# A change to a kernel

A Trainium2 kernel in raw Bass. Each change is traced through the code before it is run; then its result is given, and at the end why.

## The inputs

The reference program's inputs, by name, type and shape:

~~~text
L0_attn_X: float32 [4, 1024, 128]
L0_attn_Wq: float32 [128, 1024]
L0_attn_Wk: float32 [128, 1024]
L0_attn_Wv: float32 [128, 1024]
L0_attn_Wpost: float32 [1024, 128]
L0_ffn_router_w: float32 [8, 128]
L0_ffn_w1: float32 [8, 128, 256]
L0_ffn_w2: float32 [8, 256, 128]
L0_c: float32 [4, 128]
L0_wmod: float32 [128, 768]
L1_attn_Wq: float32 [128, 128]
L1_attn_Wk: float32 [128, 128]
L1_attn_Wv: float32 [128, 128]
L1_attn_Wo: float32 [128, 128]
L1_ffn_gate_w: float32 [8, 128]
L1_ffn_w1: float32 [8, 128, 128]
L1_ffn_b1: float32 [8, 128]
L1_ffn_w2: float32 [8, 128, 128]
L1_ffn_b2: float32 [8, 128]
L1_ffn_w3: float32 [8, 128, 128]
L1_ffn_b3: float32 [8, 128]
L1_ffn_sw1: float32 [256, 128]
L1_ffn_sw2: float32 [256, 128]
L1_ffn_sw3: float32 [128, 256]
L1_c: float32 [4, 128]
L1_wmod: float32 [128, 768]
L2_attn_wq: float32 [128, 32]
L2_attn_bq: float32 [32]
L2_attn_wqc: float32 [32, 0]
L2_attn_bqc: float32 [0]
L2_attn_wqr: float32 [128, 128]
L2_attn_bqr: float32 [128]
L2_attn_wkv: float32 [128, 32]
L2_attn_bkv: float32 [32]
L2_attn_wkr: float32 [128, 128]
L2_attn_bkr: float32 [128]
L2_attn_wkc: float32 [32, 0]
L2_attn_bkc: float32 [0]
L2_attn_wv: float32 [32, 128]
L2_attn_bv: float32 [128]
L2_attn_wo: float32 [128, 128]
L2_attn_bo: float32 [128]
L2_ffn_ln_gamma: float32 [128]
L2_ffn_ln_beta: float32 [128]
L2_ffn_abel_w: float32 [128, 128]
L2_ffn_abel_b: float32 [128]
L2_ffn_moe_gate_w: float32 [128, 8]
L2_ffn_moe_gate_b: float32 [8]
L2_ffn_ew1: float32 [8, 128, 256]
L2_ffn_eb1: float32 [8, 256]
L2_ffn_ew2: float32 [8, 256, 128]
L2_ffn_eb2: float32 [8, 128]
L2_ffn_gens: float32 [3, 128, 128]
L2_ffn_gc_w: float32 [256, 1]
L2_ffn_gc_b: float32 [1]
L2_c: float32 [4, 128]
L2_wmod: float32 [128, 768]
L3_attn_Wq_w: float32 [128, 128]
L3_attn_Wq_b: float32 [128]
L3_attn_Wk_w: float32 [128, 128]
L3_attn_Wk_b: float32 [128]
L3_attn_Wv_w: float32 [128, 128]
L3_attn_Wv_b: float32 [128]
L3_attn_Wo_w: float32 [128, 128]
L3_attn_Wo_b: float32 [128]
L3_attn_Ww_w: float32 [16, 128]
L3_attn_Ww_b: float32 [16]
L3_attn_Wr_w: float32 [16, 128]
L3_attn_Wr_b: float32 [16]
L3_ffn_gate_w: float32 [8, 128]
L3_ffn_gate_b: float32 [8]
L3_ffn_w1: float32 [8, 512, 128]
L3_ffn_b1: float32 [8, 512]
L3_ffn_w2: float32 [8, 128, 512]
L3_ffn_b2: float32 [8, 128]
L3_c: float32 [4, 128]
L3_wmod: float32 [128, 768]
~~~

## The kernel

This version passes the check below. Parts that the changes do not touch are left out, as marked.

~~~python
from contextlib import ExitStack
import concourse.bass as bass
from concourse import mybir
F32 = mybir.dt.float32
F32R = mybir.dt.float32r
BF16 = mybir.dt.bfloat16
I32 = mybir.dt.int32
U32 = mybir.dt.uint32
ALU = mybir.AluOpType
ACT = mybir.ActivationFunctionType
AX = mybir.AxisListType.X
P = 128
BATCH = 4
SEQ = 1024
TILES = SEQ // P
NT = BATCH * TILES
TOK = BATCH * SEQ
# ... lines 18 to 80 left out
def residual(nc, t, sem, name, store=None):
# ... lines 82 to 84 left out
    half = TILES // 2
    with nc.Block() as block:
        @block.tensor
        def _(pe):
            for c in range(NCH):
                if c >= 4:
                    pe.wait_ge(s_add, c - 3)
                for i in range(half):
                    mm = pe.transpose(t.PS[:, c % 4, i * P:(i + 1) * P],
                                      t.YT[:, (c * half + i) * P:(c * half + i + 1) * P], t.ident[:])
                mm.then_inc(s_tr, 1)
        @block.vector
        def _(dve):
            for c in range(NCH):
                dve.wait_ge(s_tr, c + 1)
                x = t.X[:, c * half:(c + 1) * half, :]
# ... lines 101 to 110 left out
def norm_transpose(nc, t, sem, name, layer, shift, scale):
# ... lines 112 to 118 left out
    half = TILES // 2
    with ExitStack() as ctx:
# ... lines 121 to 124 left out
        with nc.Block() as block:
# ... lines 126 to 168 left out
            def _(act):
# ... lines 170 to 176 left out
                for c in range(NCH):
                    act.wait_ge(s_tr, c + 1)
                    b = c // 2
                    act.activation(t.HT[:, c * CH:(c + 1) * CH], t.PS[:, c % 4, :], ACT.Identity,
                                   bias=t.MOD[:, layer, shift, b:b + 1],
                                   scale=t.MOD[:, layer, scale, b:b + 1]).then_inc(s_ht, 1)
            @block.tensor
            def _(pe):
                for c in range(NCH):
# ... lines 186 to 188 left out
                    for i in range(half):
                        mm = pe.transpose(t.PS[:, c % 4, i * P:(i + 1) * P], xc[:, c * half + i, :], t.ident[:])
# ... lines 191 to 193 left out
def route(nc, t, sem, name, src, router, bias, kind):
# ... lines 195 to 200 left out
    shape = [P, NT, EXPERTS]
    with ExitStack() as ctx:
        def sb(n, s, dt=F32):
            return ctx.enter_context(nc.sbuf_tensor(f"{name}_{n}", s, dt))
        lg, rest = sb("lg", shape), sb("rest", shape)
        top, first, second = sb("top", shape), sb("first", shape), sb("second", shape)
# ... lines 207 to 212 left out
        with nc.Block() as block:
# ... lines 214 to 225 left out
            def _(act):
# ... lines 227 to 232 left out
                for b in range(BATCH):
                    act.wait_ge(s_tr, b + 1)
                    act.activation(t.GT[0:GATE_ROWS, b * SEQ:(b + 1) * SEQ], gt_ps[b][0:GATE_ROWS, 0:SEQ],
                                   ACT.Copy).then_inc(s_gt, 1)
            @block.vector
            def _(dve):
# ... lines 239 to 270 left out
                done(dve.tensor_tensor(second[:], places, bcast(wheref[:, :, 1], EXPERTS), ALU.is_equal))
# ... lines 272 to 274 left out
                else:
                    if kind == TOP2_SOFTMAX:
# ... lines 277 to 281 left out
                        done(dve.tensor_tensor(rest[:], second[:], bcast(total[:], EXPERTS), ALU.mult))
                        done(dve.tensor_tensor(w[:], w[:], rest[:], ALU.add))
                    done(dve.tensor_tensor(first[:], first[:], second[:], ALU.add))
# ... lines 285 to 292 left out
def experts(nc, t, sem, name, src, acc, hid, w1_d, w2_d, b1_d, b2_d, act_fn, gate_at):
# ... lines 294 to 306 left out
    with ExitStack() as ctx:
        def sb(n, s, dt=F32):
            return ctx.enter_context(nc.sbuf_tensor(f"{name}_{n}", s, dt))
# ... lines 310 to 320 left out
        with nc.Block() as block:
            @block.sync
            def _(sp):
# ... lines 324 to 331 left out
                with sp.Fori(0, EXPERTS // 2 - 1) as i:
# ... lines 333 to 338 left out
            def _(pe):
# ... lines 340 to 364 left out
                with pe.Fori(0, EXPERTS // 2) as i:
# ... lines 366 to 374 left out
            def _(act):
                act.sem_inc(s_g, 2)
                with act.Fori(0, EXPERTS // 2) as i:
                    for u in range(units):
                        k = u // NCH
                        for part in range(parts):
# ... lines 381 to 392 left out
                            if part == 0:
                                act.wait_ge(s_gp, i * units + u + 1)
                                act.wait_ge(s_t, i * units + u + 1)
                                act.activation(gate[:, u % 2], g_ps[u % 2], ACT.Copy).then_inc(s_g, 1)
            @block.vector
            def _(dve):
# ... lines 399 to 416 left out
                with dve.Fori(0, EXPERTS // 2) as i:
# ... lines 418 to 425 left out
            def _(pool):
                pool.memset(acc[:], 0.0).then_inc(s_a, 2)
                with pool.Fori(0, EXPERTS // 2) as i:
# ... lines 429 to 434 left out
def gate_in_place(nc, t, sem, name, layer, gate):
    s = sem(f"{name}_gate_applied")
    with nc.Block() as block:
        @block.vector
        def _(dve):
            for b in range(BATCH):
                y = t.YT[:, b * SEQ:(b + 1) * SEQ]
                dve.tensor_scalar(y, y, t.MOD[:, layer, gate, b:b + 1], None, ALU.mult).then_inc(s, 1)
            dve.wait_ge(s, BATCH)
def open_gates(nc, t, sem, name, d, ctx, router, bias=None):
# ... lines 445 to 466 left out
def ffn0(nc, t, sem, d):
    with ExitStack() as ctx:
        router, _ = open_gates(nc, t, sem, "f0", d, ctx, d["L0_router"])
        route(nc, t, sem, "f0", t.HT, router, None, TOP2_SOFTMAX)
        experts(nc, t, sem, "f0", t.HT, t.YT, 2 * P, d["L0_w1"], d["L0_w2"], None, None, None, 0)
        gate_in_place(nc, t, sem, "f0", 0, GATE_B)
def ffn3(nc, t, sem, d):
    with ExitStack() as ctx:
        router, bias = open_gates(nc, t, sem, "f3", d, ctx, d["L3_router"], d["L3_router_b"])
        route(nc, t, sem, "f3", t.HT, router, bias, TOP1)
        experts(nc, t, sem, "f3", t.HT, t.YT, 4 * P, d["L3_w1"], d["L3_w2"], d["L3_b1"], d["L3_b2"],
                ACT.Relu, EXPERTS)
        gate_in_place(nc, t, sem, "f3", 3, GATE_B)
def glu_experts(nc, t, sem, name, src, acc, w_d, b_d):
# ... lines 481 to 491 left out
    with ExitStack() as ctx:
        def sb(n, s, dt=F32):
            return ctx.enter_context(nc.sbuf_tensor(f"{name}_{n}", s, dt))
# ... lines 495 to 501 left out
        with nc.Block() as block:
            @block.sync
            def _(sp):
# ... lines 505 to 509 left out
                with sp.Fori(0, EXPERTS // 2 - 1) as i:
# ... lines 511 to 515 left out
            def _(pe):
# ... lines 517 to 537 left out
                with pe.Fori(0, EXPERTS // 2) as i:
# ... lines 539 to 547 left out
            def _(act):
                act.sem_inc(s_g, 1)
                act.sem_inc(s_h, 2)
                with act.Fori(0, EXPERTS // 2) as i:
                    def gates(u):
                        act.wait_ge(s_gp, i * units + u + 1)
                        act.wait_ge(s_x3, i * units + u + 1)
                        act.activation(gate[:, u % 2], g_ps, ACT.Copy).then_inc(s_g, 1)
# ... lines 556 to 564 left out
            def _(dve):
# ... lines 566 to 568 left out
                with dve.Fori(0, EXPERTS // 2) as i:
# ... lines 570 to 596 left out
            def _(pool):
                pool.memset(acc[:], 0.0).then_inc(s_a, 2)
                with pool.Fori(0, EXPERTS // 2) as i:
# ... lines 600 to 611 left out
        def sb(n, s, dt=F32):
            return ctx.enter_context(nc.sbuf_tensor(f"{name}_{n}", s, dt))
# ... lines 614 to 667 left out
def ffn1(nc, t, sem, d):
    with ExitStack() as ctx:
        router, _ = open_gates(nc, t, sem, "f1", d, ctx, d["L1_router"])
        route(nc, t, sem, "f1", t.HT, router, None, SOFTMAX_TOP2)
        glu_experts(nc, t, sem, "f1", t.HT, t.YT, d["L1_w"], d["L1_b"])
        shared_expert(nc, t, sem, "f1", t.HT, t.YT, d)
# ... lines 674 to 678 left out
def matrix_exponentials(nc, t, sem, d):
    s_in, s_v, s_mm = sem("expm_loaded"), sem("expm_vector_steps"), sem("expm_products")
    s_sq = sem("expm_squarings")
    FIRST = 22
    shape = [P, 2 * ROTATIONS, P]
    with ExitStack() as ctx:
        def sb(n, s, dt=F32):
            return ctx.enter_context(nc.sbuf_tensor(f"expm_{n}", s, dt))
# ... lines 687 to 689 left out
        ones = sb("ones", [P, P])
# ... lines 691 to 695 left out
        with nc.Block() as block:
            @block.sync
            def _(sp):
                sp.dma_start(b1[:], d["L2_gens"]).then_inc(s_in, 16)
                sp.dma_start(table[:], d["expm_table"]).then_inc(s_in, 16)
            @block.tensor
            def _(pe):
# ... lines 703 to 709 left out
                for m in range(ROTATIONS):
                    last = pe.matmul(ps[:, m, :], ones[:], a[:, 2 * m, :], start=True, stop=True)
# ... lines 712 to 720 left out
                with pe.Fori(0, SQUARINGS) as k:
# ... lines 722 to 728 left out
            def _(dve):
# ... lines 730 to 735 left out
                dve.wait_ge(s_in, 32)
                done(dve.memset(ones[:], 1.0))
# ... lines 738 to 766 left out
                with dve.Fori(0, SQUARINGS) as k:
# ... lines 768 to 782 left out
def norm_features(nc, t, sem, xn, d):
    s_in, s_one = sem("n2_loaded"), sem("n2_ones_ready")
    s_mean, s_c, s_sq = sem("n2_means"), sem("n2_centred"), sem("n2_squares")
    s_var, s_v, s_sd, s_xn = sem("n2_variances"), sem("n2_vector_steps"), sem("n2_deviation"), sem("n2_normalised")
    with ExitStack() as ctx:
        def sb(n, s, dt=F32):
            return ctx.enter_context(nc.sbuf_tensor(f"n2_{n}", s, dt))
        affine, ones = sb("affine", [P, 2]), sb("ones", [P, P])
# ... lines 791 to 793 left out
        with nc.Block() as block:
            @block.sync
            def _(sp):
                sp.dma_start(affine[:], d["L2_norm"]).then_inc(s_in, 16)
            @block.tensor
            def _(pe):
                def variances(c):
# ... lines 801 to 803 left out
                    pe.matmul(var_ps[c % 2], ones[:], sq[:, c % 2], start=True, stop=True).then_inc(s_var, 1)
                pe.wait_ge(s_one, 1)
                for c in range(NCH):
                    if c >= 2:
                        pe.wait_ge(s_c, c - 1)
                    pe.matmul(mean_ps[c % 2], ones[:], t.HT[:, c * CH:(c + 1) * CH],
# ... lines 810 to 827 left out
            def _(dve):
# ... lines 829 to 838 left out
                dve.memset(ones[:], 1.0 / P).then_inc(s_one, 1)
                dve.wait_ge(s_in, 16)
# ... lines 841 to 858 left out
def mix(nc, t, sem, xn, d):
    s_in, s_w = sem("m2_loaded"), sem("m2_mix_weights_ready")
    s_p, s_a, s_m = sem("m2_products"), sem("m2_abel_ready"), sem("m2_moe_ready")
    s_z, s_g, s_v = sem("m2_mix_logits"), sem("m2_mix_gates"), sem("m2_vector_steps")
    with ExitStack() as ctx:
        def sb(n, s, dt=F32):
            return ctx.enter_context(nc.sbuf_tensor(f"m2_{n}", s, dt))
# ... lines 866 to 868 left out
        with nc.Block() as block:
            @block.sync
            def _(sp):
                sp.dma_start(wa[:], d["L2_abel_w"]).then_inc(s_in, 16)
                sp.dma_start(ba[:], d["L2_abel_b"]).then_inc(s_in, 16)
                sp.dma_start(mw[:], d["L2_mix_w"]).then_inc(s_in, 16)
                sp.dma_start(mb[:], d["L2_mix_b"].broadcast_to((P, 1))).then_inc(s_in, 16)
            @block.tensor
            def _(pe):
# ... lines 878 to 884 left out
                pe.wait_ge(s_in, 64)
                pe.wait_ge(s_w, 1)
                for c in range(NCH):
# ... lines 888 to 892 left out
                    pe.matmul(t.PS[:, 2 + c % 2, :], t.C[:], t.YT[:, part], start=True, stop=True).then_inc(s_p, 1)
# ... lines 894 to 897 left out
            def _(act):
# ... lines 899 to 903 left out
                act.wait_ge(s_in, 64)
# ... lines 905 to 913 left out
            def _(dve):
                dve.wait_ge(s_in, 64)
# ... lines 916 to 920 left out
                for c in range(NCH):
# ... lines 922 to 936 left out
                    dve.tensor_tensor(t.YT[:, part], moe[:, k], abel[:, k], ALU.add).then_inc(s_v, 1)
def ffn2(nc, t, sem, d):
    with ExitStack() as ctx:
# ... lines 940 to 945 left out
        experts(nc, t, sem, "f2", xn, t.YT, 2 * P, d["L2_w1"], d["L2_w2"], d["L2_b1"], d["L2_b2"], ACT.Gelu, 0)
        mix(nc, t, sem, xn, d)
        gate_in_place(nc, t, sem, "f2", 2, GATE_B)
HEADS = 16
HD = P // HEADS
def attention3(nc, t, sem, d):
    Q, K, V, W, R = 0, P, 2 * P, 3 * P, 3 * P + HEADS
    COLS = 3 * P + 2 * HEADS
    s_in, s_p, s_qkv = sem("a3_loaded"), sem("a3_projected"), sem("a3_biased")
# ... lines 955 to 957 left out
    with ExitStack() as ctx:
        def sb(n, s, dt=F32):
            return ctx.enter_context(nc.sbuf_tensor(f"a3_{n}", s, dt))
# ... lines 961 to 969 left out
        with nc.Block() as block:
            @block.sync
            def _(sp):
                sp.dma_start(w[:], d["L3_qkvwr"]).then_inc(s_in, 16)
                sp.dma_start(bias[:], d["L3_qkvwr_b"].broadcast_to((P, COLS))).then_inc(s_in, 16)
                sp.dma_start(wo[:], d["L3_wo"]).then_inc(s_in, 16)
                sp.dma_start(bo[:], d["L3_bo"]).then_inc(s_in, 16)
            @block.tensor
            def _(pe):
                pe.wait_ge(s_in, 64)
# ... lines 980 to 984 left out
                for s in range(BATCH):
                    pe.wait_ge(s_o, s + 1)
                    for half in range(2):
                        c = 2 * s + half
                        if c >= 2:
                            pe.wait_ge(s_ot, c - 1)
                        for i in range(4):
                            j = 4 * half + i
                            mm = pe.transpose(t.PS[:, 4 + half, i * P:(i + 1) * P],
                                              o[:, s % 2, j * P:(j + 1) * P], t.ident[:])
                        mm.then_inc(s_tr, 1)
                    for half in range(2):
                        c = 2 * s + half
# ... lines 998 to 1000 left out
                        pe.matmul(t.PS[:, 6 + half, :], wo[:], ot[:, c * CH:(c + 1) * CH], start=True,
                                  stop=True).then_inc(s_y, 1)
            @block.scalar
            def _(act):
# ... lines 1005 to 1007 left out
                for c in range(NCH):
                    act.wait_ge(s_tr, c + 1)
                    act.activation(ot[:, c * CH:(c + 1) * CH], t.PS[:, 4 + c % 2, :], ACT.Copy).then_inc(s_ot, 1)
            @block.vector
            def _(dve):
# ... lines 1013 to 1020 left out
                dve.wait_ge(s_in, 64)
# ... lines 1022 to 1025 left out
                for half, buf in ((0, prod), (1, sv)):
                    tl = slice(half * NT // 2, (half + 1) * NT // 2)
                    sq = buf[:].rearrange("p a b -> p (a b)").rearrange("p (i f) -> p i f", f=2 * P)
                    dve.tensor_tensor(sq, qkv[:, tl, Q:V], qkv[:, tl, Q:V], ALU.mult).then_inc(s_s, 1)
                for half, buf in ((0, prod), (1, sv)):
                    tl = slice(half * NT // 2, (half + 1) * NT // 2)
                    sq = buf[:].rearrange("p a b -> p (a b)").rearrange("p (i f) -> p i f", f=2 * P)
                    dve.wait_ge(s_s, half + 1)
# ... lines 1034 to 1056 left out
                def gated(c):
                    dve.wait_ge(s_y, c + 1)
                    dve.tensor_scalar(t.YT[:, c * CH:(c + 1) * CH], t.PS[:, 6 + c % 2, :], bo[:, 0:1],
# ... lines 1060 to 1092 left out
def causal_attention(nc, t, sem, name, layer, w_d, rows, rope_d, bias_d, down_d, scale):
    J, GROUPS = 4, HEADS // 4
    NS = 8 * J
    KEYS = [7, 8]
    groups = []
    for c in range(2):
        for kt in range(KEYS[c]):
            many = {4: 1, 3: 1, 2: 2, 1: 4}[4 - first_query(c, kt)]
            groups += [(c, kt, tuple(range(j, j + many))) for j in range(0, J, many)]
    NG, NG0 = len(groups), sum(g[0] == 0 for g in groups)
    assert NG % 2 == 0 and NG0 % 2 == 0
    KT = sum(KEYS)
    s_in, s_cst, s_cv = sem(f"{name}_loaded"), sem(f"{name}_values_cleared"), sem(f"{name}_constants")
    s_pj, s_pv0 = sem(f"{name}_projected"), sem(f"{name}_values_projected")
    s_a, s_d = sem(f"{name}_batch_scalar_steps"), sem(f"{name}_batch_vector_steps")
# ... lines 1108 to 1114 stand in the diff
    s_T = sem(f"{name}_blocks_transposed")
    s_ed, s_ea = sem(f"{name}_blocks_by_vector"), sem(f"{name}_blocks_by_scalar")
    s_pv = sem(f"{name}_values_weighted")
    s_at = sem(f"{name}_heads_copied")
    s_att = sem(f"{name}_heads_transposed")
    s_rc, s_o = sem(f"{name}_sums_inverted"), sem(f"{name}_heads_normalised")
    s_ot, s_oc, s_y = sem(f"{name}_rows_transposed"), sem(f"{name}_rows_copied"), sem(f"{name}_output")
    s_yt = sem(f"{name}_gated")
    s_bt = sem(f"{name}_batch_stages")
    s_r, s_g = sem(f"{name}_rotary_products"), sem(f"{name}_gelu")
    biased = bias_d is not None
    with ExitStack() as ctx:
        def sb(n, s, dt=F32):
            return ctx.enter_context(nc.sbuf_tensor(f"{name}_{n}", s, dt))
        w, rope = sb("w", [P, 6, P]), sb("rope", [P, 2, SEQ])
# ... lines 1130 to 1138 stand in the diff
        qs, ks = sb("qs", [P, J, SEQ], F32R), sb("ks", [P, SEQ], F32R)
        probs = [[sb(f"p{c}_{i}", [P, J, (2 * i + c + 1) * P]) for i in range(4)] for c in range(2)]
        nmax = sb("nmax", [P, NS])
        blk = sb("blk", [P, 2 * J * CH])
        turned = blk[:, 2 * CH:4 * CH].rearrange("p (r f) -> p r f", r=2)
        latent = blk[0:32, 4 * CH:6 * CH]
        oT = blk[:, 0:2 * CH]
        at, rec = sb("at", [P, CH]), sb("rec", [P, 4, J])
        o = sb("o", [P, TILES, P])
        vT = o[:].rearrange("p i f -> p (i f)")
        score_ps = [t.PS[:, 2 * k:2 * k + 2, :].rearrange("p b f -> p (b f)") for k in range(2)]
        blk_ps = [t.PS[:, 4 + k, :] for k in range(2)]
        at_ps, tr_ps = t.PS[:, 6, :], t.PS[:, 7, :]
# ... lines 1152 to 1159 left out
        def half(c, tiles_behind):
            out = []
            for n, (u, kt, heads) in enumerate(groups):
                if u == c:
                    out.append(("T", n))
                    if heads[-1] == J - 1:
                        x = kt + (KEYS[0] if c else 0)
                        if kt or c:
                            out.append(("W", x - 1))
                        if c and kt == 0:
                            out.append(("N", 0))
                        if c and kt == 1:
                            out.append(("H", 0))
                    for _ in range(tiles_behind(n - NG0 * c)):
# ... lines 1174 to 1180 stand in the diff
        with nc.Block() as block:
            @block.sync
            def _(sp):
# ... lines 1184 to 1203 stand in the diff
                        pool.wait_ge(s_st, it + 1)
                        pool.tensor_copy(pick[:], picks[:, bass.ds(g, 1)].rearrange("p a k f -> p (a k) f")).then_inc(s_pool, 1)
                        pool.wait_ge(s_vt, b + 1)
                        pool.wait_ge(s_pv, it * KT + 3)
                        pool.tensor_copy(vst[:, :, :, 0:HD],
                                         vb[:, :, bass.ds(g * J * HD, J * HD)].rearrange("p i (j e) -> p i j e", e=HD)).then_inc(s_pool, 1)
            @block.tensor
# ... lines 1211 to 1217 stand in the diff
                        pe.wait_ge(s_P, b * GROUPS * NS + 2)
                        for r in range(2):
                            if c:
                                pe.wait_ge(s_d, b * 8 + 2 * r + 2)
                            for k in range(2):
                                mm = pe.matmul(t.PS[:, 2 * r + k, :], w[:, 2 * r + k, :], x, start=True, stop=True)
                            mm.then_inc(s_pj, 1)
                    for c in range(2):
                        x = t.HT[:, bass.ds(b * SEQ + c * CH, CH)]
                        pe.wait_ge(s_o, b * GROUPS * 2 + 1)
                        if biased:
                            pe.sem_inc(s_bt, 1)
# ... lines 1230 to 1232 left out
                    if biased:
# ... lines 1234 to 1245 left out
                    def stacks(it):
                        pe.wait_ge(s_pool, it * 2 + 1)
                        pe.wait_ge(s_P, it * NS + 2)
                        for r in range(2):
                            for c in range(2):
                                pe.matmul(t.PS[:, 2 * r + c, :], pick[:, 2 * r, :], high[:, r, c * CH:(c + 1) * CH],
                                          start=True, stop=False)
                                mm = pe.matmul(t.PS[:, 2 * r + c, :], pick[:, 2 * r + 1, :],
                                               low[:, r, c * CH:(c + 1) * CH], start=False, stop=True)
                        mm.then_inc(s_st, 1)
                    def score(it, c, n):
                        i, q, j = tile_of(c, n)
# ... lines 1258 to 1265 stand in the diff
                            pe.matmul(score_ps[N % 2][:, k0:k1], qs[:, j, q * P:(q + 1) * P], ks[:, k0:k1],
                                      start=True, stop=(k1 < width))
                        pe.matmul(score_ps[N % 2][:, q * P:width], ident_bf[:], mask[:], start=False,
                                  stop=True).then_inc(s_S, 1)
                    def transpose_group(it, n):
                        c, kt, heads = groups[n]
                        if kt == 0:
                            pe.wait_ge(s_P, it * NS + 4 * J * c + 4 * heads[-1] + 6)
                        pe.wait_ge(s_ea if n % 2 else s_ed, it * (NG // 2) + n // 2 + 1)
                        i0 = first_query(c, kt)
                        for m, j in enumerate(heads):
                            for i in range(i0, 4):
# ... lines 1278 to 1306 left out
                    def step(it, more):
                        for c, order in enumerate((first, second)):
                            for what, n in order:
                                if what == "T":
                                    transpose_group(it, n)
                                elif what == "W":
                                    weigh(it, n)
                                elif what == "H":
                                    heads_back(it, n)
                                elif what == "S" and c == 0:
                                    score(it, 1, n)
                                elif what == "S" and more:
                                    score(it + 1, 0, n)
                                elif what == "N" and more:
                                    stacks(it + 1)
                    stacks(b * GROUPS)
                    for n in range(4 * J):
                        score(b * GROUPS, 0, n)
                    with pe.Fori(0, GROUPS - 1) as g:
                        step(b * GROUPS + g, True)
                    step(b * GROUPS + GROUPS - 1, False)
                    for c in range(2):
                        pe.wait_ge(s_o, (b + 1) * GROUPS * 2 + 1)
# ... lines 1330 to 1338 left out
            def _(act):
                act.sem_inc(s_ea, 1)
                act.wait_ge(s_in, LOADED)
                with act.Fori(0, BATCH) as b:
                    for c in range(2):
                        part = slice(c * CH, (c + 1) * CH)
                        for r in range(2):
                            if biased:
# ... lines 1347 to 1350 left out
                                act.wait_ge(s_d, b * 8 + 4 * c + 2 * r + 1)
                            act.activation(high[:, r, part], rot[:, r], ACT.Copy, scale=scale if r == 0 else 1.0).then_inc(s_a, 1)
                    if biased:
                        for c in range(2):
                            act.wait_ge(s_pv0, b * 4 + c + 1)
                            act.activation(latent[:, c * CH:(c + 1) * CH], t.PS[0:32, 6 + c, :], ACT.Gelu,
                                           bias=bd[:, 0:1]).then_inc(s_a, 1)
                    for c in range(2):
                        act.wait_ge(s_pv0, b * (4 if biased else 2) + (2 if biased else 0) + c + 1)
                        a = act.activation(vT[:, c * CH:(c + 1) * CH], t.PS[:, 6 + c, :],
                                           ACT.Identity if biased else ACT.Copy,
                                           **({"bias": bias[:, 4:5]} if biased else {}))
                        a.then_inc(s_a, 1)
# ... lines 1364 to 1373 stand in the diff
                        if n == 0:
                            act.wait_ge(s_T, it * NG + (NG if c else NG0))
                        act.wait_ge(s_mx, it * NS + N + 1)
                        act.activation(probs[c][i][:, j, :], score_ps[N % 2][:, 0:(q + 1) * P], ACT.Exp,
                                       bias=nmax[:, N:N + 1]).then_inc(s_P, 1)
                    def copy_group(it, n):
                        c, kt, heads = groups[n]
                        x = kt + KEYS[0] * c
                        base, before = place(x)
                        size = (4 - first_query(c, kt)) * P
                        act.wait_ge(s_T, NG + it * NG + n + 1)
                        act.wait_ge(s_pv, it * KT + before + 4)
                        act.activation(blk[:, base + heads[0] * size:base + (heads[-1] + 1) * size],
                                       blk_ps[1][:, 0:len(heads) * size], ACT.Copy).then_inc(s_ea, 1)
                    def step(it, more):
                        for c, order in enumerate((first, second)):
                            for what, n in order:
                                if what == "T" and n % 2:
                                    copy_group(it, n)
                                elif what == "S" and c == 0:
                                    exponentiate(it, 1, n)
                                elif what == "S" and more:
                                    exponentiate(it + 1, 0, n)
                                elif what == "N" and more:
                                    stacks(it + 1)
                    stacks(b * GROUPS)
                    for n in range(4 * J):
                        exponentiate(b * GROUPS, 0, n)
                    with act.Fori(0, GROUPS - 1) as g:
                        step(b * GROUPS + g, True)
                    step(b * GROUPS + GROUPS - 1, False)
                    for c in range(2):
                        act.wait_ge(s_ot, b * 4 + 2 + c + 1)
                        act.activation(oT[:, c * CH:(c + 1) * CH], t.PS[:, 6 + c, :], ACT.Copy).then_inc(s_oc, 1)
            @block.vector
            def _(dve):
                dve.sem_inc(s_st, 1)
                dve.sem_inc(s_S, 1)
                dve.sem_inc(s_P, 2)
                dve.sem_inc(s_T, NG)
                dve.sem_inc(s_ed, 1)
                dve.sem_inc(s_pv, 3)
                dve.sem_inc(s_at, 1)
# ... lines 1417 to 1425 stand in the diff
                        for r in range(2):
                            x_ps, r_ps = t.PS[:, 2 * r, :], t.PS[:, 2 * r + 1, :]
                            dve.wait_ge(s_pj, b * 4 + 2 * c + r + 1)
                            if c:
                                dve.wait_ge(s_a, b * NA + r + 1)
                            if biased:
                                dve.scalar_tensor_tensor(rot[:, r], x_ps, bias[:, 2 * r:2 * r + 1], rope[:, 0, part],
                                                         ALU.add, ALU.mult).then_inc(s_r, 1)
                                dve.scalar_tensor_tensor(turned[:, r], r_ps, bias[:, 2 * r + 1:2 * r + 2], rope[:, 1, part],
                                                         ALU.add, ALU.mult).then_inc(s_r, 1)
                            else:
                                dve.tensor_tensor(rot[:, r], x_ps, rope[:, 0, part], ALU.mult).then_inc(s_r, 1)
                                dve.tensor_tensor(turned[:, r], r_ps, rope[:, 1, part], ALU.mult).then_inc(s_r, 1)
                            dve.wait_ge(s_r, b * 8 + 4 * c + 2 * r + 2)
                            dve.tensor_tensor(rot[:, r], rot[:, r], turned[:, r], ALU.add).then_inc(s_d, 1)
                            dve.wait_ge(s_d, b * 8 + 4 * c + 2 * r + 1)
                            dve.wait_ge(s_a, b * NA + 2 * c + r + 1)
                            dve.scalar_tensor_tensor(low[:, r, part], rot[:, r], scale if r == 0 else 1.0,
                                                     high[:, r, part].bitcast(F32), ALU.mult, ALU.subtract).then_inc(s_d, 1)
                    for c in range(2):
# ... lines 1446 to 1456 stand in the diff
                        dve.wait_ge(s_S, 1 + it * NS + N + 1)
                        dve.tensor_reduce(nmax[:, N:N + 1], score_ps[N % 2][:, 0:(q + 1) * P], AX, ALU.max,
                                          negate=True).then_inc(s_mx, 1)
                    def copy_group(it, n):
                        c, kt, heads = groups[n]
                        x = kt + KEYS[0] * c
                        base, before = place(x)
                        size = (4 - first_query(c, kt)) * P
                        dve.wait_ge(s_T, NG + it * NG + n + 1)
                        dve.wait_ge(s_pv, it * KT + before + 4)
                        dve.tensor_copy(blk[:, base + heads[0] * size:base + (heads[-1] + 1) * size],
                                        blk_ps[0][:, 0:len(heads) * size]).then_inc(s_ed, 1)
                    def heads_out(it, c):
# ... lines 1470 to 1480 left out
                    def step(it, g, more):
                        for c, order in enumerate((first, second)):
                            for what, n in order:
                                if what == "T" and n % 2 == 0:
                                    copy_group(it, n)
                                elif what == "W" and n == KEYS[0] - 1:
                                    heads_out(it, 0)
                                elif what == "H" and n == 0:
                                    normalise(it, g, 0)
                                elif what == "H":
                                    heads_out(it, 1)
                                    normalise(it, g, 1)
                                elif what == "S" and c == 0:
# ... lines 1494 to 1502 stand in the diff
                        step(b * GROUPS + g, g, True)
                    step(b * GROUPS + GROUPS - 1, GROUPS - 1, False)
                    for c in range(2):
                        dve.wait_ge(s_y, b * 2 + c + 1)
                        y = t.YT[:, bass.ds(b * SEQ + c * CH, CH)]
                        dve.tensor_scalar(y, t.PS[:, 6 + c, :], bias[:, 5:6] if biased else 0.0,
                                          t.MOD[:, layer, GATE_A, bass.ds(b, 1)], ALU.add, ALU.mult).then_inc(s_yt, 1)
def attention1(nc, t, sem, d):
    causal_attention(nc, t, sem, "a1", 1, d["L1_attn_w"], d, d["L1_rope"], None, None, HD ** -0.5)
def attention2(nc, t, sem, d):
    causal_attention(nc, t, sem, "a2", 2, d["L2_attn_w"], d, d["L2_rope"], (d["L2_attn_b"], d["L2_latent_b"]),
                     d["L2_down"], HD ** -0.5)
def attention0(nc, t, sem, d):
    WIDE = 64
    PAIRS = HEADS // 2
    NS, NB = 8, 16
    scale = WIDE ** -0.5
# ... lines 1520 to 1524 left out
    s_S, s_mx = sem("a0_scores"), sem("a0_maxima")
# ... lines 1526 to 1535 left out
    with ExitStack() as ctx:
        def sb(n, s, dt=F32):
            return ctx.enter_context(nc.sbuf_tensor(f"a0_{n}", s, dt))
        wqk, wv, wo = sb("wqk", [P, 2, 2, P]), sb("wv", [P, P]), sb("wo", [P, PAIRS, P])
        ones = sb("ones", [P, WIDE])
        hb = sb("hb", [P, SEQ])
        qs, kh, kl = (sb(n, [P, 2, SEQ], F32R) for n in ("qs", "kh", "kl"))
        vst = sb("vst", [P, TILES, P])
        probs = [sb(f"p{c}", [P, 2, 4, SEQ]) for c in range(2)]
        nmax, sums, rec = sb("nmax", [P, 2 * NS]), sb("sums", [P, 2, NS]), sb("rec", [P, 2, NS])
        diag = sb("diag", [P, NS, P])
        spread = sb("spread", [P, CH])
        blk = sb("blk", [P, 4, CH])
        at = sb("at", [P, PAIRS, SEQ])
        score_ps = [t.PS[:, 2 * k:2 * k + 2, :].rearrange("p b f -> p (b f)") for k in range(2)]
        blk_ps = [t.PS[:, 4 + k, :] for k in range(2)]
        at_ps, rec_ps = t.PS[:, 6, :], t.PS[:, 7, :]
        first, second = [], []
        for kt in range(TILES):
            first += [("B", kt), ("S", kt)]
            second += [("B", kt)] + ([("P", kt)] if kt < 4 else [("S", 2 * kt - 8), ("S", 2 * kt - 7)])
        orders = [first, second]
        with nc.Block() as block:
            @block.sync
            def _(sp):
# ... lines 1561 to 1563 left out
                with sp.Fori(0, BATCH) as b:
                    with sp.Fori(0, PAIRS) as p:
# ... lines 1566 to 1573 left out
            def _(pool):
                pool.sem_inc(s_rb, 1)
                pool.sem_inc(s_dg, 2)
                pool.memset(ones[:], 1.0).then_inc(s_one, 1)
                with pool.Fori(0, BATCH * PAIRS) as it:
                    for c in range(2):
                        pool.wait_ge(s_rc, it * 2 + c + 2)
                        pool.wait_ge(s_rb, it * 2 + c + 1)
                        pool.tensor_tensor(diag[:], t.ident[:].unsqueeze(1).broadcast_to((P, NS, P)),
                                           bcast(rec[:, c], P), ALU.mult).then_inc(s_dg, 1)
            @block.tensor
            def _(pe):
                def project(J, k, offset):
# ... lines 1587 to 1589 left out
                    if k < 2:
                        pe.wait_ge(s_P, J * 2 * NS + 2)
                    else:
                        pe.wait_ge(s_lo, J * 4 + k - 1)
                    for c in range(2):
                        mm = pe.matmul(score_ps[r][:, c * CH:(c + 1) * CH], wqk[:, h, r, :],
                                       t.HT[:, bass.ds(offset + c * CH, CH)], start=True, stop=True)
                    mm.then_inc(s_pj, 1)
                def score(J, c, n):
# ... lines 1599 to 1601 left out
                    pe.wait_ge(s_P, J * 2 * NS + NS * c + n + 1)
                    q = qs[:, j, (4 * c + i) * P:(4 * c + i + 1) * P]
                    for part in (kh, kl):
                        for g in range(2):
                            mm = pe.matmul(score_ps[n % 2][:, g * CH:(g + 1) * CH], q, part[:, j, g * CH:(g + 1) * CH],
                                           start=(part is kh), stop=(part is kl))
                    mm.then_inc(s_S, 1)
# ... lines 1609 to 1620 left out
                def blocks(it, c, kt):
                    U = 2 * it + c
                    if kt == 0:
                        pe.wait_ge(s_P, U * NS + NS + 2)
# ... lines 1625 to 1637 left out
                for n in range(NS):
                    score(0, 0, n)
                with pe.Fori(0, BATCH) as b:
                    with pe.Fori(0, PAIRS) as p:
                        it = b * PAIRS + p
                        after = ((it + 1) // PAIRS) % BATCH * SEQ
# ... lines 1644 to 1651 left out
                        for c in range(2):
                            for what, n in orders[c]:
                                if what == "B":
                                    blocks(it, c, n)
                                elif what == "P":
                                    project(it + 1, n, after)
                                elif c == 0:
# ... lines 1659 to 1663 left out
                            for j in range(2):
                                mm = pe.matmul(rec_ps[WIDE * j:WIDE * (j + 1), :], ones[:],
# ... lines 1666 to 1677 left out
            def _(act):
                def split_high(J, k):
                    h, r = k // 2, k % 2
                    act.wait_ge(s_pj, J * 4 + k + 1)
                    dst = (qs, kh)[r][:, h, :]
                    act.activation(dst, score_ps[r], ACT.Copy, scale=scale if r == 0 else 1.0).then_inc(s_hi, 1)
                def exponentiate(J, c, n):
                    j, i = n // 4, n % 4
                    act.wait_ge(s_mx, J * 2 * NS + NS * c + n + 1)
                    act.activation(probs[c][:, j, i, :], score_ps[n % 2], ACT.Exp,
                                   bias=nmax[:, NS * c + n:NS * c + n + 1],
# ... lines 1689 to 1693 left out
                for n in range(NS):
                    exponentiate(0, 0, n)
                with act.Fori(0, BATCH) as b:
                    act.wait_ge(s_vp, b * PAIRS * 2 + 1)
                    act.activation(hb[:], t.HT[:, bass.ds(b * SEQ, SEQ)], ACT.Copy).then_inc(s_hb, 1)
                    with act.Fori(0, PAIRS) as p:
# ... lines 1700 to 1702 left out
                        act.activation(vst[:, 4:8, :].rearrange("p i f -> p (i f)"), blk_ps[1], ACT.Copy).then_inc(s_va, 1)
                        for c in range(2):
                            U = 2 * it + c
                            for what, n in orders[c]:
                                if what == "B":
# ... lines 1708 to 1710 left out
                                    act.activation(blk[:, 2 * (n % 2) + 1, :], blk_ps[1], ACT.Copy).then_inc(s_ea, 1)
                                elif what == "P":
                                    split_high(it + 1, n)
                                elif c == 0:
# ... lines 1715 to 1727 left out
            def _(dve):
                def split_low(J, k):
                    h, r = k // 2, k % 2
                    dve.wait_ge(s_hi, J * 4 + k + 1)
                    if r == 0:
                        rows = qs[WIDE:, h, :]
                        dve.scalar_tensor_tensor(rows, score_ps[0][WIDE:], scale, rows.bitcast(F32), ALU.mult,
                                                 ALU.subtract).then_inc(s_lo, 1)
                    else:
                        dve.tensor_tensor(kl[:, h, :], score_ps[1], kh[:, h, :].bitcast(F32),
                                          ALU.subtract).then_inc(s_lo, 1)
                def maximum(J, c, n):
                    dve.wait_ge(s_S, J * 2 * NS + NS * c + n + 1)
                    dve.tensor_reduce(nmax[:, NS * c + n:NS * c + n + 1], score_ps[n % 2], AX, ALU.max,
                                      negate=True).then_inc(s_mx, 1)
                def invert_sums(it, c):
                    U = 2 * it + c
                    dve.wait_ge(s_P, U * NS + NS + 2)
# ... lines 1746 to 1762 left out
                for n in range(NS):
                    maximum(0, 0, n)
                with dve.Fori(0, BATCH) as b:
                    with dve.Fori(0, PAIRS) as p:
# ... lines 1767 to 1770 left out
                        for c in range(2):
                            U = 2 * it + c
                            for what, n in orders[c]:
                                if what == "B":
# ... lines 1775 to 1782 left out
                                elif what == "P":
                                    split_low(it + 1, n)
                                elif c == 0:
# ... lines 1786 to 1790 left out
                    for c in range(2):
                        y = t.YT[:, bass.ds(b * SEQ + c * CH, CH)]
                        dve.tensor_tensor(y, t.PS[:, 6 + c, :], t.HT[:, bass.ds(b * SEQ + c * CH, CH)],
                                          ALU.add).then_inc(s_z, 1)
                    for c in range(2):
                        dve.wait_ge(s_z, b * 2 + c + 1)
                        y = t.YT[:, bass.ds(b * SEQ + c * CH, CH)]
                        dve.tensor_scalar(y, y, t.MOD[:, 0, GATE_A, bass.ds(b, 1)], None, ALU.mult).then_inc(s_yt, 1)
def program(nc, d, out, phases=None):
    with ExitStack() as ctx:
        def sb(name, shape, dt=F32):
            return ctx.enter_context(nc.sbuf_tensor(name, shape, dt))
        in_use = []
        def sem(name):
            in_use.append(nc.alloc_semaphore(name))
            return in_use[-1]
# ... lines 1807 to 1811 left out
        t.X, t.HT, t.YT = sb("X", [P, NT, P]), sb("HT", [P, TOK]), sb("YT", [P, TOK])
        t.MOD, t.iota8 = sb("MOD", [P, LAYERS, 6, BATCH]), sb("iota8", [P, EXPERTS])
        t.ident, t.ident_bf = sb("ident", [P, P]), sb("ident_bf", [P, P], BF16)
        t.PS = ctx.enter_context(nc.psum_tensor("PS", [P, 8, CH], F32))
# ... lines 1816 to 1861 left out
def layout(inputs):
    import numpy as np
    def a(name):
        return np.asarray(inputs[name])
    def c(x):
        return np.ascontiguousarray(x)
    out = {"L0_attn_X": c(a("L0_attn_X")),
           "c_T": c(np.concatenate([a(f"L{l}_c") for l in range(LAYERS)]).T)}
    for l in range(LAYERS):
        out[f"L{l}_wmod"] = c(a(f"L{l}_wmod"))
    out["ident"] = np.eye(P, dtype=np.float32)
    out["iota8"] = np.tile(np.arange(EXPERTS, dtype=np.float32), (P, 1))
    sel = np.zeros((P, 2 * EXPERTS, P), np.float32)
# ... lines 1875 to 1881 left out
    wrap = np.arange(9) % 8
    qk = np.stack([heads("L0_attn_Wq"), heads("L0_attn_Wk")], 3)
    out["L0_qk"] = c(np.concatenate([qk, qk], 4)[wrap])
# ... lines 1885 to 1890 left out
    out["L1_w"] = c(np.stack([a("L1_ffn_w1").transpose(0, 2, 1), a("L1_ffn_w3").transpose(0, 2, 1),
                              a("L1_ffn_w2").transpose(0, 2, 1)], 2))
    out["L1_b"] = c(np.stack([a("L1_ffn_b1"), a("L1_ffn_b3"), a("L1_ffn_b2")], 2))
    out["L1_shared"] = c(np.concatenate([a("L1_ffn_sw1").T.reshape(P, 2, P), a("L1_ffn_sw2").T.reshape(P, 2, P),
                                         a("L1_ffn_sw3").T.reshape(2, P, P).transpose(1, 0, 2)], 1))
    gens = a("L2_ffn_gens")
    out["L2_gens"] = c(np.stack([gens, gens.transpose(0, 2, 1)], 1).reshape(2 * ROTATIONS, P, P).transpose(1, 0, 2))
    table = np.stack([THETA * 2.0 ** np.arange(SQUARINGS + 1), 2.0 ** -np.arange(SQUARINGS + 1)])
    table[0, -1] = 3e38
    out["expm_table"] = c(np.broadcast_to(table.astype(np.float32), (P, 2, SQUARINGS + 1)))
    out["L2_norm"] = c(np.stack([a("L2_ffn_ln_gamma"), a("L2_ffn_ln_beta")], 1))
    out["L2_router"] = c(a("L2_ffn_moe_gate_w"))
    out["L2_router_b"] = c(a("L2_ffn_moe_gate_b"))[None]
    out["L2_w1"] = c(a("L2_ffn_ew1"))
    out["L2_b1"] = c(a("L2_ffn_eb1").reshape(EXPERTS, 2, P).transpose(0, 2, 1))
    out["L2_w2"] = c(a("L2_ffn_ew2"))
    out["L2_b2"] = c(a("L2_ffn_eb2"))[:, :, None]
    out["L2_abel_w"] = c(a("L2_ffn_abel_w"))
# ... lines 1909 to 1915 stand in the diff
    for h in range(HEADS):
        for kind, places in enumerate(terms):
            for place in places:
                for e in range(HD):
                    picks[h * HD + e, h // 4, kind, 32 * (h % 4) + HD * place + e] = 1.0
    out["picks"] = picks.reshape(P, -1)
    f = np.arange(P)
    def rope(inverse_frequency, minus):
        angle = np.arange(SEQ, dtype=np.float32)[None, :] * inverse_frequency[:, None]
        return c(np.stack([np.cos(angle), np.where(minus[:, None], -np.sin(angle), np.sin(angle))], 1))
    one = np.float32(10000.0) ** (-np.arange(HD // 2, dtype=np.float32) * np.float32(2.0) / np.float32(HD))
    out["L1_rope"] = rope(one[(f % HD) // 2], f % 2 == 0)
    q, k = a("L1_attn_Wq").T, a("L1_attn_Wk").T
    out["L1_attn_w"] = c(np.stack([q, q[:, f ^ 1], k, k[:, f ^ 1], a("L1_attn_Wv").T, a("L1_attn_Wo").T], 1))
    two = np.float32(1.0) / np.float32(10000.0) ** (np.arange(0, P, 2, dtype=np.float32) / np.float32(P))
# ... lines 1931 to 1933 left out
    v = np.zeros((P, P), np.float32)
    v[0:32] = a("L2_attn_wv")
    out["L2_attn_w"] = c(np.stack([q, q[:, swap], k, k[:, swap], v, a("L2_attn_wo")], 1))
    qb, kb = a("L2_attn_bqr"), a("L2_attn_bkr")
    out["L2_attn_b"] = c(np.stack([qb, qb[swap], kb, kb[swap], a("L2_attn_bv"), a("L2_attn_bo")], 1))
# ... lines 1939 to 1941 left out
    out["L3_qkvwr"] = c(np.concatenate([a(f"L3_attn_{n}_w").T for n in names], 1))
    out["L3_qkvwr_b"] = c(np.concatenate([a(f"L3_attn_{n}_b") for n in names]))[None]
# ... lines 1944 to 1952 left out
def kernel(**inputs):
# ... lines 1954 to 1958 left out
    d = {k[3:]: nc.dram_tensor(k, v.shape, mybir.dt.from_np(v.dtype), kind="ExternalInput").ap()
         for k, v in arrays.items()}
    out = nc.dram_tensor("out", (BATCH, SEQ, P), F32, kind="ExternalOutput").ap()
# ... lines 1962 to 1964 left out
~~~

## The check

Each version is built for the chip and then run in the instruction-level simulator with its race detector on. The run must end, and the outputs must be finite and agree with the reference within bounds. A version can fail by a data race, a semaphore race, a deadlock, NaN or inf, wrong values, a read of memory that it has not written, or a refusal by the build. The simulator fills memory that was never written with NaN and refuses most reads of bytes that still belong to an earlier tile.

## Change 1, to the kernel above

~~~diff
--- before.py
+++ after.py
@@ -1108,7 +1108,7 @@
     s_vt = sem(f"{name}_values_transposed")
     s_pool = sem(f"{name}_group_staged")
     s_st = sem(f"{name}_stacked")
-    s_qa, s_qd = sem(f"{name}_stacks_by_scalar"), sem(f"{name}_stacks_by_vector")
+    s_qa, s_qs = sem(f"{name}_stacks_copied"), sem(f"{name}_q_rows_placed")
     s_S = sem(f"{name}_scores")
     s_mx = sem(f"{name}_maxima")
     s_P = sem(f"{name}_probabilities")
@@ -1130,9 +1130,10 @@
         bias, wd, bd = sb("bias", [P, 6]), sb("wd", [P, 32]), sb("bd", [32, 1])
         high, low = sb("high", [P, 2, SEQ], F32R), sb("low", [P, 2, SEQ], F32R)
         rot = t.YT[:, 3 * SEQ:4 * SEQ].rearrange("p (r f) -> p r f", r=2)
+        q_stack = t.YT[:, 3 * SEQ:4 * SEQ].bitcast(F32R)
         pick_f, picks = t.YT[:, SEQ:SEQ + 4 * GROUPS * P], sb("picks", [P, GROUPS, 4, P], BF16)
         vb = sb("vb", [P, TILES, P])
-        pick, head = sb("pick", [P, 4, P], F32R), sb("head", [P, J])
+        pick = sb("pick", [P, 4, P], F32R)
         mask_f, mask = t.YT[:, 0:P], sb("mask", [P, P], BF16)
         ident_bf = sb("identb", [P, P], BF16)
         vst = sb("vst", [P, TILES, J, 32])
@@ -1174,7 +1175,7 @@
                         out.append(("S", sum(w == "S" for w, _ in out)))
             return out
         first = half(0, lambda n: 1 if n < 16 else 0)
-        second = half(1, lambda n: 0 if n < 10 else (2 if n % 3 == 0 else 1))
+        second = half(1, lambda n: 0 if n < 12 else (2 if n % 2 == 0 else 1))
         second += [("S", n) for n in range(sum(w == "S" for w, _ in second), 4 * J)]
         second += [("W", KT - 1), ("H", 1)]
         NA = 8 if biased else 6
@@ -1184,20 +1185,23 @@
                 sp.dma_start(w[:], w_d).then_inc(s_in, 16)
                 sp.dma_start(rope[:], rope_d).then_inc(s_in, 16)
                 sp.dma_start(pick_f, rows["picks"]).then_inc(s_in, 16)
-                sp.dma_start(head[:], rows["head_rows"]).then_inc(s_in, 16)
                 sp.dma_start(mask_f, rows["causal"]).then_inc(s_in, 16)
                 if biased:
                     sp.dma_start(bias[:], bias_d[0]).then_inc(s_in, 16)
                     sp.dma_start(wd[:], down_d).then_inc(s_in, 16)
                     sp.dma_start(bd[:], bias_d[1]).then_inc(s_in, 16)
-            LOADED = 16 * (8 if biased else 5)
+                with sp.Fori(0, BATCH * GROUPS) as it:
+                    sp.wait_ge(s_qa, it * 2 + 2)
+                    for j in range(J):
+                        sp.dma_start(qs[32 * j:32 * j + 32, j].bitcast(F32), q_stack[32 * j:32 * j + 32].bitcast(F32)).then_inc(s_qs, 16)
+            LOADED = 16 * (7 if biased else 4)
             @block.gpsimd
             def _(pool):
                 pool.memset(vst[:], 0.0).then_inc(s_cst, 1)
                 pool.wait_ge(s_cst, 1)
                 pool.memset(vst[:, :, :, HD:HD + 1], 1.0).then_inc(s_cst, 1)
                 pool.wait_ge(s_cst, 2)
-                pool.wait_ge(s_cv, 3)
+                pool.wait_ge(s_cv, 4)
                 with pool.Fori(0, BATCH) as b:
                     with pool.Fori(0, GROUPS) as g:
                         it = b * GROUPS + g
@@ -1211,7 +1215,7 @@
             def _(pe):
                 pe.wait_ge(s_in, LOADED)
                 pe.wait_ge(s_cst, 2)
-                pe.wait_ge(s_cv, 3)
+                pe.wait_ge(s_cv, 4)
                 with pe.Fori(0, BATCH) as b:
                     for c in range(2):
                         x = t.HT[:, bass.ds(b * SEQ + c * CH, CH)]
@@ -1258,8 +1262,7 @@
                         N = 4 * J * c + n
                         width = (q + 1) * P
                         if N == 0:
-                            pe.wait_ge(s_qa, it * 3 + 3)
-                            pe.wait_ge(s_qd, it * 2 + 2)
+                            pe.wait_ge(s_qs, it * 64 + 64)
                         pe.wait_ge(s_P, it * NS + N + 1)
                         for k0 in range(0, width, CH):
                             k1 = min(width, k0 + CH)
@@ -1364,10 +1367,8 @@
                     def stacks(it):
                         act.wait_ge(s_st, it + 2)
                         act.wait_ge(s_S, it * NS + 1)
+                        act.activation(q_stack, score_ps[0], ACT.Copy).then_inc(s_qa, 1)
                         act.activation(ks[:], score_ps[1], ACT.Copy).then_inc(s_qa, 1)
-                        act.wait_ge(s_qd, it * 2 + 2)
-                        for j in (2, 3):
-                            act.activation(qs[:, j], score_ps[0], ACT.Copy, scale=head[:, j:j + 1]).then_inc(s_qa, 1)
                     def exponentiate(it, c, n):
                         i, q, j = tile_of(c, n)
                         N = 4 * J * c + n
@@ -1417,9 +1418,10 @@
                 dve.sem_inc(s_o, 1)
                 dve.wait_ge(s_in, LOADED)
                 dve.tensor_copy(picks[:].rearrange("p g k f -> p (g k f)"), pick_f).then_inc(s_cv, 1)
+                dve.memset(qs[:].bitcast(F32), 0.0).then_inc(s_cv, 1)
                 dve.tensor_copy(mask[:], mask_f).then_inc(s_cv, 1)
                 dve.tensor_copy(ident_bf[:], t.ident[:]).then_inc(s_cv, 1)
-                dve.wait_ge(s_cv, 3)
+                dve.wait_ge(s_cv, 4)
                 with dve.Fori(0, BATCH) as b:
                     for c in range(2):
                         part = slice(c * CH, (c + 1) * CH)
@@ -1446,11 +1448,6 @@
                         dve.wait_ge(s_ot, b * 4 + c + 1)
                         last = dve.tensor_copy(vb[:, 4 * c:4 * c + 4, :], t.PS[:, 6 + c, :].rearrange("p (i f) -> p i f", f=P))
                     last.then_inc(s_vt, 1)
-                    def stacks(it):
-                        dve.wait_ge(s_st, it + 2)
-                        dve.wait_ge(s_S, it * NS + 1)
-                        for j in (0, 1):
-                            dve.tensor_scalar(qs[:, j], score_ps[0], head[:, j:j + 1], None, ALU.mult).then_inc(s_qd, 1)
                     def maximum(it, c, n):
                         i, q, j = tile_of(c, n)
                         N = 4 * J * c + n
@@ -1494,9 +1491,6 @@
                                     maximum(it, 1, n)
                                 elif what == "S" and more:
                                     maximum(it + 1, 0, n)
-                                elif what == "N" and more:
-                                    stacks(it + 1)
-                    stacks(b * GROUPS)
                     for n in range(4 * J):
                         maximum(b * GROUPS, 0, n)
                     with dve.Fori(0, GROUPS - 1) as g:
@@ -1909,7 +1903,6 @@
     out["L2_abel_b"] = c(a("L2_ffn_abel_b"))[:, None]
     out["L2_mix_w"] = c(a("L2_ffn_gc_w").reshape(2, P).T)
     out["L2_mix_b"] = c(a("L2_ffn_gc_b"))[None]
-    out["head_rows"] = np.kron(np.eye(4, dtype=np.float32), np.ones((32, 1), np.float32))
     out["causal"] = np.triu(np.full((P, P), -3e38, np.float32), 1)
     picks = np.zeros((P, HEADS // 4, 4, P), np.float32)
     terms = ([0, 1], [2, 3], [0, 2], [1, 3])
~~~

### Trace

1. The hunks, in order.
   - Semaphores: `s_qd` goes and `s_qs` comes; `s_qa` keeps its name but changes count.
   - Buffers: `q_stack`, an F32R view of `t.YT[:, 3 * SEQ:4 * SEQ]` (the bytes of `rot`), is added; `head` goes.
   - Schedule: `second` uses `n < 12` and `n % 2` in place of `n < 10` and `n % 3`.
   - SP: the `head` load goes, and a loop of 16 trips with four DMAs each copies `q_stack` rows to `qs`. `LOADED` becomes 7 or 4 loads.
   - Pool and PE: `s_cv` wait is 4. PE at N == 0 waits only `s_qs`.
   - ACT `stacks`: two full copies from PSUM banks 0-1 and 2-3.
   - DVE: a memset of `qs` is added; `stacks` and both its calls are removed.
   - `layout`: `head_rows` goes.

2. Load count. The remaining loads are `w`, `rope`, `pick_f` and `mask_f`, which is 4; `bias`, `wd` and `bd` make 7. `LOADED` is 64 or 112, equal to what is issued on `s_in`. The new DMAs increment `s_qs`, not `s_in`.

3. Constants. DVE increments `s_cv` by picks, memset, mask and ident: 4. All three waiters use 4. No engine waits for an intermediate value, so completion order among the four does not matter.

4. Are the right values placed in `qs`? `head_rows` was `kron(eye(4), ones(32,1))`, so column j was one on rows 32j to 32j+31. Old `qs[:, j]` was the stack masked to those rows. Now the memset zeros every row, and `qs[32 * j:32 * j + 32, j]` gets the same 32 rows of `q_stack`. For j = 3 these are rows 96 to 127, shape [32, 1024] on both sides. Nothing later writes the other rows, so the zeros last through all 16 groups. Rounding to F32R happens at the ACT write; multiplication by 1.0 changed nothing before. Values agree.

5. Is the memset finished before the first DMA writes `qs`? SP waits `s_qa >= 2`. ACT reaches that after `act.wait_ge(s_st, it + 2)`; with the initial 1 this needs one PE stack, and PE passed `pe.wait_ge(s_cv, 4)` first. The chain memset, `s_cv`, PE, `s_st`, ACT, `s_qa`, SP orders it.

6. `s_qa` by hand. Each group adds 2. SP at it = 0 waits 2, at it = 7 waits 16, at it = 15 waits 32; the final total is 32. Both copies are therefore complete before the DMAs. This also covers `ks`, whose direct wait on PE was removed: `ks` copy, `s_qa`, SP, DMA, `s_qs`, PE.

7. `s_qs` by hand. Four DMAs add 64 per group. PE waits 64 at it = 0, 512 at it = 7 and 1024 at it = 15. The Trainium skill's DMA page warns that DMAs sharing a semaphore can fill each other's counts. Here the wait is for the whole sum of all four. Could group 1's DMAs add early? They need `s_qa >= 4`, and ACT's group-1 copies need `s_S >= NS + 1 = 33`, initial 1 plus all 32 scores of group 0. Those come after PE passed 64. The counts do not mix.

8. Overwrite hazards in `qs` and `ks`. Group it+1's ACT copies wait for all prior scores through `s_S`, and the DMAs follow ACT. All reads of the former `qs` and `ks` have ended. `q_stack` itself is rewritten by ACT only after those scores, which came after the old DMAs' full count.

9. `q_stack` shares bytes with `rot`. Does the next batch's DVE write to `rot` hit a DMA still reading? At b = 1, PE projections wait `s_P >= 4*32 + 2 = 130`: all 128 exponentials, hence all scores, hence `s_qs` = 256. DVE writes `rot` after `s_pj`. Closed. In the other direction, ACT's first stack copy follows PE `stacks`, which reads `low`. PE's wait for the final `low` stands in omitted lines (1234 to 1245 or near them), but that wait concerns a read that the change leaves alone. DVE's write of `low` for r = 1, c = 1 is also its last read of `rot`; the two `high` reads by ACT precede that through `s_a`. The new write is ordered if `low` is.

10. Other users of that YT region. `pick_f` covers 1024 to 3071 and `mask_f` 0 to 127; neither meets 3072 to 4095. The output `y` for b = 3 does meet it, but it waits on `s_y` after the batch's attention, which consumed every score. For b = 0 to 2, `y` ends at column 3071 or earlier.

11. PSUM. ACT alone now reads banks 0-3 after a stack. Before PE overwrites them, `pe.wait_ge(s_P, it * NS + 2)` says all exponentials are done, and each exponential followed its maximum. The first score then waits for both ACT copies through `s_qs`. DVE `maximum` waits `s_S >= 1 + it*NS + N + 1`, so the deleted DVE waits on `s_st` and `s_S` leave no read unordered, and no same-bank overlap appears.

12. Schedule. Groups per key tile for c = 0: 4,4,4,2,2,1,1 = 18. For c = 1: 4,4,4,4,2,2,1,1 = 22, so NG = 40. Relative n from 12 to 21 gives 2,1,2,1,2,1,2,1,2,1 = 15 scores. The append line adds score 15. Total 16, with no duplicate, before ("W", 14) and ("H", 1). "N" is emitted after relative group 3, well ahead of the first score at 12.

13. Could the order deadlock? PE's `stacks(it+1)` needs all 32 exponentials of `it`, whose last 16 stand in `first`. ACT then copies, SP transfers, and PE meets `s_qs` at relative group 12. Between them PE needs only block copies that ACT and DVE issue in the same list order. ACT's `exponentiate(it+1, 0, 0)` needs `s_T >= (it+1)*40 + 18`: initial 40 plus 40*it + 18 transposes, all of c = 0, done earlier. The late score 15 precedes the next step's c = 0 transposes on all engines; the wait for heads 3 is `(it+1)*32 + 18`, equal to 2 + 16 exponentials. No cycle.

14. Legality. SP DMAs view both sides as F32, so there is no cast, which the Trainium skill restricts to GpSimd. Partitions come from dim 0, in runs of 32, with a contiguous last dim. Neither side is PSUM. The ACT output is F32R in SBUF at 4-byte alignment. Space shrinks by `head`. One point stays open: `qs`, an F32R matmul operand, is now written by a memset and by DMAs under F32 views. The bytes are zeros or already rounded. The Trainium skill does not say whether the build demands an F32R producer.

15. Weighing. No count, order or value fault was found. The riskiest access is the DMA read of `q_stack` over `rot`, closed by `pe.wait_ge(s_qs, it * 64 + 64)` together with DVE's `s_pj` wait, and against ACT's own rewrite of `q_stack` together with ACT's `s_S` wait. The remaining risk is a build refusal over the F32 views of `qs`. The forecast is that the version passes.

Verdict before the run: it passes the check (chance of passing: 73 in 100).

### Result

The version passed the check.

## Why change 1 passed

A near version was refused by the build:

~~~text
ValueError: only gpsimd can initiate dmas that cast (dtypes that differ, or float32r to float32r), but attempted to cast in_=AP(tensor=SBTensorHandle(name='YT', shape=VecI64([128, 4096]), dtype=dt.float32r, base_partition=0, manual_sbuf_range=None, manual_base_name=None, donated_from=None), offset=3072, ap=[[4096, 32], [1, 1024]], const_val=None, runtime_checks=(), dep_tracking_offset=None) to out=AP(tensor=SBTensorHandle(name='a1_qs', shape=VecI64([128, 4, 1024]), dtype=dt.float32r, base_partition=0, manual_sbuf_range=None, manual_base_name=None, donated_from=None), offset=0, ap=[[4096, 32], [1, 1024]], const_val=None, runtime_checks=(), dep_tracking_offset=None)
[cut]
~~~

From that version to this one:

~~~diff
--- before.py
+++ after.py
@@ -1176,5 +1176,5 @@
             return out
         first = half(0, lambda n: 1 if n < 16 else 0)
-        second = half(1, lambda n: 0 if n < 10 else (2 if n % 3 == 0 else 1))
+        second = half(1, lambda n: 0 if n < 12 else (2 if n % 2 == 0 else 1))
         second += [("S", n) for n in range(sum(w == "S" for w, _ in second), 4 * J)]
         second += [("W", KT - 1), ("H", 1)]
@@ -1194,5 +1194,5 @@
                     sp.wait_ge(s_qa, it * 2 + 2)
                     for j in range(J):
-                        sp.dma_start(qs[32 * j:32 * j + 32, j], q_stack[32 * j:32 * j + 32]).then_inc(s_qs, 16)
+                        sp.dma_start(qs[32 * j:32 * j + 32, j].bitcast(F32), q_stack[32 * j:32 * j + 32].bitcast(F32)).then_inc(s_qs, 16)
             LOADED = 16 * (7 if biased else 4)
             @block.gpsimd
~~~

The easiest place to break is the new copy on the sync queue. `q_stack` is declared with `.bitcast(F32R)` and `qs` is an F32R buffer, so a plain DMA between them counts as a cast although the dtypes match. The line that keeps it right is `sp.dma_start(qs[32 * j:32 * j + 32, j].bitcast(F32), q_stack[32 * j:32 * j + 32].bitcast(F32))`. The near version lacked both F32 views, and the message names exactly its two operands, YT at offset 3072 and `a1_qs`, both float32r: "only gpsimd can initiate dmas that cast (dtypes that differ, or float32r to float32r)". The rule comes from the message. The DMA page of the Trainium skill agrees: a float32r destination always casts, and casting is SWDGE only.

The near version's other difference, the `second` schedule, is not in the message. Both schedules issue 16 scores: 15 inside `half` plus one appended with `n < 12`.

Order holds in the code. ACT's two copies raise `s_qa` by 2, `sp.wait_ge(s_qa, it * 2 + 2)` holds the DMAs, and `pe.wait_ge(s_qs, it * 64 + 64)` demands all four. ACT's `s_S` wait keeps the next group's copies behind every earlier score.

The trace in hindsight. The forecast was right. Step 14 decided the build question by seeing F32 views on both DMA sides, and steps 5 to 9 closed the ordering with counts that recount correctly: 2 per group on `s_qa`, 64 per group on `s_qs`, 33 on `s_S`, 130 on `s_P`. No count is false, but step 13 is too narrow where it says that between the stacks and relative group 12 PE needs only block copies: `second` also places ("H", 0) after relative group 7, so PE's `heads_back(it, 0)` runs there and DVE's `heads_out(it, 0)` and `normalise(it, g, 0)` stand in the same list order. Their bodies are partly left out, and the passing run bears out that no cycle arises. Step 9 rested partly on left-out lines for PE's wait on the final `low`. Step 12 used group sizes from `first_query`, whose body is not printed, though the `probs` shapes support them.

The result settles step 14's doubt for this case: `qs`, an F32R matmul operand written by a memset and by the DMAs from `q_stack` in SBUF through F32 views, is accepted. It also bears out steps 9 and 13 in the simulator. A chip run was not run.

To carry over. When a copy into a float32r buffer moves to a DMA on the sync queue, check the dtype of both operands as the DMA sees them: float32r to float32r counts as a cast, which F32 views on both sides avoid, as here. Then check that the consumer waits for the full sum of all the DMAs.
